# A change to a kernel

A Trainium2 kernel in raw Bass for eight cores. Each change is traced through the code before it is run; then its result is given, and at the end why.

## The inputs

From the reference program:

~~~python
kernel_name = 'mk_conv_seq_d2_conv_nchw512_594d44'
~~~

The reference program's inputs, by name, type and shape, before any split over the cores:

~~~text
x: float32 [8, 512, 32, 32]
L0_conv_w_qkv: float32 [1536, 512]
L0_conv_w_proj: float32 [512, 512]
L0_conv_gamma: float32 [512]
L0_conv_beta: float32 [512]
L1_conv_norm_w: float32 [512]
L1_conv_norm_b: float32 [512]
L1_conv_qkv_w: float32 [1536, 512]
L1_conv_qkv_b: float32 [1536]
L1_conv_proj_w: float32 [512, 512]
L1_conv_proj_b: float32 [512]
~~~

## The kernel

This version passes the check below. Parts that the changes do not touch are left out, as marked.

~~~python
import math
from contextlib import ExitStack
import concourse.bass as bass
import concourse.mybir as mybir
import numpy as np
F32 = mybir.dt.float32
F16 = mybir.dt.float16
ALU = mybir.AluOpType
ACT = mybir.ActivationFunctionType
AX = mybir.AxisListType
CORES = 8
LAYERS = 2
P = 128
HALF = 64
COLS = 512
GROUP = 64
EPS = 1e-5
WEIGHT_SCALE = 16.0
SHIFT_UNIT = 1024.0
HEADROOM = 256.0
# ... lines 21 to 29 stand in the diff
V_SLOTS = ((16, 25), (16, 30), (18, 30))
LAST_V_SLOTS = (0, 5)
PART_SLOTS = (13, 28)
# ... lines 33 to 39 stand in the diff
QKV, PROJ = "qkv", "proj"
WEIGHT_SETS = (((0, 0), (QKV, 0, 2), (18, 20, 22, 24)), ((0, 1), (QKV, 0, 3), (3, 5, 7, 9)),
               ((0, 1), (QKV, 1, 0), (20, 22, 24, 26)), ((0, 2), (PROJ, 0), (4, 6, 22, 24)),
               ((0, 2), (QKV, 1, 1), (8, 10, 18, 20)), ((0, 3), (QKV, 1, 2), (7, 9, 11, 13)),
               ((1, 0), (QKV, 1, 3), (18, 20, 22, 24)), ((1, 2), (PROJ, 1), (4, 6, 22, 24)))
def spread(pieces, first, last):
    slots = last + 1 - first
    return {first + n: (-(-pieces * n // slots), -(-pieces * (n + 1) // slots)) for n in range(slots)}
def build_program():
    C, N = 512, 1024
    CT = C // P
    PAIRS = CT
    MT = N // P
    NH = N // COLS
    QT = COLS // P
    PW = 3 * P
    ATT = PAIRS * SLOTS
    UNITS = ATT // MT
    RING = 4
    EXP_SCALE = float(HALF) ** -0.5 / WEIGHT_SCALE ** 2
    UNSCALE = 1.0 / WEIGHT_SCALE ** 2
    SHIFT_BONUS = math.log(HEADROOM) / EXP_SCALE / SHIFT_UNIT
    VW, VL = 136, 72
    assert (MT, NH, 2 * NH * MT) == (8, 2, SLOTS)
    nc = bass.Bass("TRN2", target_bir_lowering=False)
    x = nc.dram_tensor("x", (C, N), F32, kind="ExternalInput").ap()
    w_qkv = [nc.dram_tensor(f"w_qkv{n}", (C, 3 * C), F32, kind="ExternalInput").ap() for n in range(LAYERS)]
    w_proj = [nc.dram_tensor(f"w_proj{n}", (C, C), F32, kind="ExternalInput").ap() for n in range(LAYERS)]
    params_dram = nc.dram_tensor("channel_params", (P, 8 * CT), F32, kind="ExternalInput").ap()
    out = nc.dram_tensor("out", (C, N), F32, kind="ExternalOutput").ap()
    items = []
    for L in range(LAYERS):
        items += [("v", L, 0, 1)]
        for p in range(PAIRS):
            if p < PAIRS - 1:
                items += [("qk", L, p + 1, k) for k in range(4)]
            else:
                items += [("v", L, p, 1)]
            if p:
                items += [("turn", L, p - 1, half) for half in range(NH)]
            if p < PAIRS - 1:
                items += [("v", L, p + 1, half) for half in range(2 if p < PAIRS - 2 else 1)]
            if p == PAIRS - 1:
                items += [("part", L, ot, nh) for ot in range(CT) for nh in range(NH)]
        items += [("turn", L, PAIRS - 1, half) for half in range(NH)]
        items += [("final", L, ot, nh) for ot in range(CT) for nh in range(NH)]
    INDEX = {item: n for n, item in enumerate(items)}
    DVE_FREES = {item: n for n, item in enumerate(i for i in items if i[0] != "part")}
    ACT_FREES = {item: n for n, item in enumerate(i for i in items if i[0] == "part")}
    HIGHS = {item: n for n, item in enumerate(i for i in items if i[0] in ("qk", "v", "turn"))}
# ... lines 90 to 121 stand in the diff
                if n % 3 == 2:
                    evict[QK_FIRST[p] + n + 1].append(("qk", p + 1, n // 3))
        if p:
            for half, t in enumerate(TURN_SLOTS[p]):
                evict[t + 1].append(("turn", p - 1, half))
        def deal(its, size, first, last):
            pieces = [(it, k) for it in its for k in range(size)]
            for t, (k0, k1) in spread(len(pieces), first, last).items():
                parts = {}
                for it, k in pieces[k0:k1]:
                    parts.setdefault(it, []).append(k)
                for it, ks in parts.items():
                    products[t].append((it, ks[0], ks[-1] + 1))
                    if ks[-1] + 1 == size:
                        evict[t + 1].append(it)
        if p < PAIRS - 1:
            deal([("v", p + 1, half) for half in range(2 if p < PAIRS - 2 else 1)], 4 * 3 * CT, *V_SLOTS[p])
        if p == PAIRS - 1:
            deal([("v", p, 1)], 4 * 3 * CT, *LAST_V_SLOTS)
            deal([("part", ot, nh) for ot in range(CT) for nh in range(NH)], 3 * (CT - 1), *PART_SLOTS)
        return maxes, products, evict
    SIDE = [side_slots(p) for p in range(PAIRS)]
    def of_layer(L, it):
        return (it[0], L, *it[1:])
    Q0, Q1, K0, K1 = ("q", 0), ("q", 1), ("k", 0), ("k", 1)
# ... lines 147 to 158 left out
    with ExitStack() as ctx:
        def sb(name, shape, dt):
            return ctx.enter_context(nc.sbuf_tensor(name, shape, dt))
        def bank(name):
            return ctx.enter_context(nc.psum_tensor(name, [P, COLS], F32))
        def sem(name):
            return ctx.enter_context(nc.semaphore(name))
# ... lines 166 to 170 left out
        x_hi = sb("x_hi", [P, CT, N], F16)
        x_lo = sb("x_lo", [P, CT, N], F16)
        q_a = sb("q_a", [P, 2, 2, N], F16)
        q_b = sb("q_b", [P, 2, 2, N], F16)
        k_a = sb("k_a", [P, 2, 2, N], F16)
        k_b = sb("k_b", [P, 2, 2, N], F16)
        v = sb("v", [P, 2, MT, 2, VW], F16)
        p_f32 = sb("p_f32", [P, RING, 2 * COLS], F32)
        p_hi = sb("p_hi", [P, 2, MT, COLS], F16)
        p_lo = sb("p_lo", [P, 2, MT, COLS], F16)
        h_f32 = xy = p_f32
        assert (RING, 2 * COLS) == (CT, N)
        o_pair = sb("o_pair", [P, MT, P], F32)
        o_hi = sb("o_hi", [P, CT, N], F16)
        o_lo = sb("o_lo", [P, CT, N], F16)
        o_hi_f32, o_lo_f32 = (t[:, :, :].rearrange("p c n -> p (c n)").bitcast(F32) for t in (o_hi, o_lo))
        open_whole = {it: o_hi_f32[:, n * COLS:(n + 1) * COLS] for n, it in enumerate((Q0, Q1, K0, K1))}
        open_whole["v"] = o_lo_f32[:, 0:COLS]
        y = sb("y", [P, CT, N], F32)
        squares = p_lo[:, :, :, :].rearrange("p b (t c) n -> p (b t) (c n)", c=N // COLS)
        rows_ident = sb("rows_ident", [P, MT + P], F32)
        row_max, ident, full_rows = rows_ident[:, 0:MT], rows_ident[:, MT:MT + P], rows_ident[:, 0:P]
        group_mean = sb("group_mean", [P, P], F32)
        params = sb("params", [P, 8 * CT], F32)
        no_bias = sb("no_bias", [P, 1], F32)
# ... lines 196 to 202 stand in the diff
        sums1 = sb("sums1", [P, 2, CT], F32)
        x_sums = sb("x_sums", [P, 2, CT], F32)
        xy_sum = sb("xy_sum", [P, CT], F32)
        y_sum, plain, plain_sq, cross = (sb(name, [P, CT], F32) for name in ("y_sum", "plain", "plain_sq", "cross"))
        mean = [sb(f"mean{n}", [P, 2, CT], F32) for n in range(2)]
        square = [sb(f"square{n}", [P, CT], F32) for n in range(2)]
        var = [sb(f"var{n}", [P, CT], F32) for n in range(2)]
        rstd = [sb(f"rstd{n}", [P, CT], F32) for n in range(2)]
        norm_a = [sb(f"norm_a{n}", [P, CT], F32) for n in range(2)]
        norm_b = [sb(f"norm_b{n}", [P, CT], F32) for n in range(2)]
        tmp = [sb(f"tmp{n}", [P, CT], F32) for n in range(2)]
        delta = sb("delta", [P, CT], F32)
# ... lines 215 to 221 stand in the diff
        x_loaded = [sem(f"x_loaded{k}") for k in range(CT)]
        w_loaded = [sem(f"w_loaded{k}") for k in range(CT)]
        pair_loaded = [sem(f"pair_loaded{p}") for p in range(1, PAIRS)]
        next_loaded = [sem(f"next_loaded{n}") for n in range(2)]
        proj_loaded, params_loaded = sem("proj_loaded"), sem("params_loaded")
        const_step, const_ready, params_ready = sem("const_step"), sem("const_ready"), sem("params_ready")
        w_high, w_low, x_high, x_low = sem("w_high"), sem("w_low"), sem("x_high"), sem("x_low")
        x_low_pool = sem("x_low_pool")
        open_made, open_act, open_low, open_rest = sem("open_made"), sem("open_act"), sem("open_low"), sem("open_rest")
        g_made, g_high, g_free, g_free_act = sem("g_made"), sem("g_high"), sem("g_free"), sem("g_free_act")
# ... lines 232 to 238 stand in the diff
        o_made, o_recip, o_read = sem("o_made"), sem("o_recip"), sem("o_read")
        links = sem("links")
        y_made, x1_made, h_made = sem("y_made"), sem("x1_made"), sem("h_made")
        squared, x_squared, x_summed = sem("squared"), sem("x_squared"), sem("x_summed")
        xy_made, xy_summed, xy_own = sem("xy_made"), sem("xy_summed"), sem("xy_own")
        sums_ready = sem("sums_ready")
        mean_made = [sem(f"mean_made{n}") for n in range(2)]
        var_ready = [sem(f"var_ready{n}") for n in range(2)]
        rstd_ready = [sem(f"rstd_ready{n}") for n in range(2)]
        norm_ready = sem("norm_ready")
        out_ready, stored = sem("out_ready"), sem("stored")
        block = ctx.enter_context(nc.Block())
        def own(h):
            return slice(h * HALF, (h + 1) * HALF)
        def shift_row(h):
            return HALF if h == 0 else 0
        def half_cols(nh):
            return slice(nh * COLS, (nh + 1) * COLS)
        def bank_of(item):
            return g_bank[INDEX[item] % 2]
        def free(item):
            return (g_free_act, ACT_FREES[item] + 1) if item[0] == "part" else (g_free, DVE_FREES[item] + 1)
        def stage(L, p):
            if L or p < 2:
                return w_in[:, p % 2, :, :]
            return y[:, :, :].rearrange("p a n -> p (a n)")[:, (p - 2) * CT * PW:(p - 1) * CT * PW]\
                .rearrange("p (k n) -> p k n", k=CT)
        def pair_cols(p):
            return slice(p * PW, (p + 1) * PW)
        def proj_cols(ot):
            return slice(3 * C + ot * P, 3 * C + (ot + 1) * P)
        def qkv_cols(p, which):
            return slice(p * PW + which * P, p * PW + (which + 1) * P)
        def bias(L, column, rows=slice(0, P)):
            return qkv_bias[rows, column:column + 1] if L else no_bias[rows, :]
# ... lines 274 to 280 left out
        def open_part(it):
            return "qk".index(it[0]), it[1]
        @block.sync
        def _(sp):
            def copy_q(L, p, h):
                sp.dma_start(q_a[own(1 - h), p % 2, h, :], q_a[own(h), p % 2, h, :]).then_inc(q_copied[h], 16)
            def copy_k(L, p, h):
                sp.dma_start(k_b[own(h), p % 2, h, :], k_a[own(h), p % 2, h, :]).then_inc(k_copied[h], 16)
            def place_shift(L, p, h, part=None):
                n = MAX_INDEX[("shift", L, p, h, part or 0)]
                sp.wait_ge(max_read, n + 1)
                r, (t0, t1), slot = shift_row(h), (0, MT), h
                if part is not None:
                    t0, t1, slot = part * QT, (part + 1) * QT, 2 * part
                row = q_b[r:r + 1, p % 2, h, t0 * P:t1 * P].rearrange("o (a n) -> o a n", a=t1 - t0)
                done = late_shift_placed if part == 1 else shift_placed[h]
# ... lines 297 to 303 left out
            def load_proj(L, part):
                if part or L:
                    sp.wait_ge(w_low, W_DONE[(PROJ, L if part else L - 1), 1 if part else CT - 1])
                k = 2 * part
# ... lines 308 to 313 left out
            def attend(L):
                for p in range(PAIRS):
                    if p < PAIRS - 1:
                        sp.wait_ge(g_high, HIGHS[("qk", L, p + 1, 1)] + 1)
# ... lines 318 to 320 left out
                    if p < PAIRS - 1:
                        sp.wait_ge(g_high, HIGHS[("qk", L, p + 1, 3)] + 1)
# ... lines 323 to 333 left out
                    if p < PAIRS - 1:
# ... lines 335 to 339 left out
            for p in range(1, PAIRS):
# ... lines 341 to 347 left out
            for n in range(CT * NH):
                ot, nh = n // NH, n % NH
                sp.wait_ge(out_ready, n + 1)
                sp.dma_start(out[ot * P:(ot + 1) * P, half_cols(nh)], y[:, ot, half_cols(nh)]).then_inc(stored, 16)
            sp.wait_ge(stored, 16 * CT * NH)
        @block.gpsimd
        def _(pool):
# ... lines 355 to 363 left out
            step(pool.memset(row_max, 0.0))
            step(pool.memset(group_mean[:, :], 0.0))
            for g in range(P // GROUP):
                area = slice(g * GROUP, (g + 1) * GROUP)
# ... lines 368 to 384 left out
            def open_layer(L):
                for n, it in enumerate(open_rests):
# ... lines 387 to 391 left out
                    if it == "v":
                        ins = pool.tensor_tensor(v[:, 0, 0:QT, :, VL:VL + HALF],
                                                 open_whole["v"].rearrange("p (m h d) -> p m h d", m=QT, h=2),
                                                 v[:, 0, 0:QT, :, 0:HALF], ALU.subtract)
                    else:
                        (which, nh), h = open_part(what), it[1]
                        upper, lower, rows = ((q_a, q_b, own(h)), (k_a, k_a, own(1 - h)))[which]
                        ins = pool.tensor_tensor(lower[rows, 0, h, half_cols(nh)], open_whole[what][own(h), :],
                                                 upper[own(h), 0, h, half_cols(nh)], ALU.subtract)
# ... lines 401 to 424 left out
        def _(pe):
# ... lines 426 to 428 left out
            def v_terms(p, mt):
                rows, terms = slice(mt * P, (mt + 1) * P), []
                for k in range(CT):
                    wh, wl = w_hi[:, k, qkv_cols(p, 2)], w_lo[:, k, qkv_cols(p, 2)]
                    terms += [(x_hi[:, k, rows], wh), (x_hi[:, k, rows], wl), (x_lo[:, k, rows], wh)]
                return terms
            def proj_terms(ot, nh, c0, c1):
                cols, terms = half_cols(nh), []
                for c in range(c0, c1):
                    wh, wl = w_hi[:, c, proj_cols(ot)], w_lo[:, c, proj_cols(ot)]
                    terms += [(wh, o_hi[:, c, cols]), (wh, o_lo[:, c, cols]), (wl, o_hi[:, c, cols])]
                return terms
            def claim(item):
                n = INDEX[item]
                if n >= 2:
                    pe.wait_ge(*free(items[n - 2]))
            def products(item, k0=0, k1=None):
                what, L, a, b = item
                g = bank_of(item)
                areas = [g[:, :]]
                if what == "qk":
                    terms = [t for k in range(CT) for t in qkv_terms(a, b // 2, k, half_cols(b % 2))]
                elif what == "v":
                    terms = [t for j in range(4) for t in v_terms(a, 4 * b + j)]
                    areas = [g[:, j * P:(j + 1) * P] for j in range(4)]
                else:
                    terms = proj_terms(a, b, *((0, CT - 1) if what == "part" else (CT - 1, CT)))
                run = len(terms) // len(areas)
                k1 = len(terms) if k1 is None else k1
                if k0 == 0:
                    claim(item)
                for k in range(k0, k1):
                    last = pe.matmul(areas[k // run], *terms[k], start=(k % run == 0), stop=(k % run == run - 1))
                if k1 == len(terms):
                    last.then_inc(g_made, 1)
# ... lines 464 to 480 stand in the diff
                pe.wait_ge(o_read, L * UNITS + 4 * p + 3 + half)
                g = bank_of(item)
                for j in range(QT):
                    last = pe.transpose(g[:, j * P:(j + 1) * P], o_pair[:, half * QT + j, :], ident[:, :])
                last.then_inc(g_made, 1)
            def scores(L, T):
                p, h, nh, mt = T // SLOTS, (T % SLOTS) // (NH * MT), (T // MT) % NH, T % MT
                st, s, G = p % 2, s_bank[T % 2], L * ATT + T
                if T == 0:
                    pe.wait_ge(open_low, (L + 1) * LOWS)
                if T == 1:
                    pe.wait_ge(open_act, (L + 1) * ACTS)
                if G >= 2:
                    pe.wait_ge(p_made, G - 1)
                if T % (NH * MT) == 0:
                    pe.wait_ge(shift_placed[h], 16 * (L * PAIRS + p + 1))
                for g, t in ((0, 0), (1, 0 if p else QK_FIRST[0] - 1)):
                    if T % SLOTS == t:
                        pe.wait_ge(q_copied[g], 16 * (L * PAIRS + p + 1))
                        pe.wait_ge(k_copied[g], 16 * (L * PAIRS + p + 1))
                if T == MT:
                    pe.wait_ge(late_shift_placed, 16 * (L + 1))
                    pe.wait_ge(open_rest, L * RESTS + OPEN_REST[(Q1, 0)] + 1)
                if T == NH * MT:
                    pe.wait_ge(open_rest, (L + 1) * RESTS)
                keys = slice(mt * P, (mt + 1) * P)
                pe.matmul(s[:, :], k_a[:, st, h, keys], q_a[:, st, h, half_cols(nh)], start=True, stop=False)
                pe.matmul(s[:, :], k_b[:, st, h, keys], q_b[:, st, h, half_cols(nh)], start=False, stop=True)\
                    .then_inc(s_made, 1)
            def weighted_sum(L, u, q):
                p, h, buf = u // 4, (u // 2) % 2, u % 2
                st, o, U = p % 2, o_bank[buf], L * UNITS + u
                if q == 0:
# ... lines 514 to 518 left out
                    if u % 4 == 0:
                        pe.wait_ge(*free(("v", L, p, 1)))
                c = q * (HALF + 1)
                for mt in range(MT):
# ... lines 523 to 525 left out
                    last = pe.matmul(o[:, c:c + HALF + 1], lo, v[:, st, mt, h, 0:HALF + 1], start=False,
                                     stop=(mt == MT - 1))
                if q == QT - 1:
                    last.then_inc(o_made, 1)
            def last_sum(L, mt):
                p, u = PAIRS - 1, UNITS - 1
# ... lines 532 to 538 left out
                for q in range(QT):
                    c, first, last = q * (HALF + 1), mt == 0 and q == 0, mt == MT - 1 and q == QT - 1
                    hi, lo = p_hi[:, buf, mt, q * P:(q + 1) * P], p_lo[:, buf, mt, q * P:(q + 1) * P]
                    pe.matmul(o[:, c:c + HALF + 1], hi, v[:, st, mt, h, 0:HALF + 1], start=first, stop=False,
                              skip_group_check=True)
                    pe.matmul(o[:, c:c + HALF], hi, v[:, st, mt, h, VL:VL + HALF], start=False, stop=False,
                              skip_group_check=True)
                    ins = pe.matmul(o[:, c:c + HALF + 1], lo, v[:, st, mt, h, 0:HALF + 1], start=False, stop=last,
                                    skip_group_check=True)
                if mt == MT - 1:
                    ins.then_inc(o_made, 1)
            def open_products(L, it, k):
                which, nh = open_part(it)
                terms = qkv_terms(0, which, k, half_cols(nh))
                for n, term in enumerate(terms):
                    last = pe.matmul(open_bank[it][:, :], *term, start=(k == 0 and n == 0),
                                     stop=(k == CT - 1 and n == len(terms) - 1))
                if k == CT - 1:
                    last.then_inc(open_made, 1)
            def open_layer(L):
                for k in range(CT):
                    pe.wait_ge(w_low, W_DONE[(QKV, L, 0), k])
                    pe.wait_ge(*x_split(L, k))
                    if k == 0 and L:
                        pe.wait_ge(o_read, L * UNITS)
                        pe.wait_ge(*free(("final", L - 1, CT - 1, NH - 1)))
                    for it in (Q0, K0, K1):
                        open_products(L, it, k)
                pe.wait_ge(open_act, L * ACTS + OPEN_ACT[("high", K1, 0)] + 1)
                if L:
                    pe.wait_ge(p_made, L * ATT)
# ... lines 570 to 576 stand in the diff
                        if k < done:
                            continue
                        c, done = k // run, k + 1
                        last = pe.matmul(open_bank["v"][:, c * P:(c + 1) * P], *terms[k], start=(k % run == 0),
                                         stop=(k % run == run - 1))
                last.then_inc(open_made, 1)
                pe.wait_ge(open_act, L * ACTS + OPEN_ACT[("whole", K1)] + 1)
                pe.wait_ge(open_low, (L + 1) * LOWS)
                size = len(terms)
                products(("v", L, 0, 1), 0, size // 2)
# ... lines 587 to 595 stand in the diff
                for p in range(PAIRS):
                    maxes, side, _ = SIDE[p]
                    for t in range(SLOTS):
# ... lines 599 to 608 stand in the diff
                            turn(L, p - 1, TURN_SLOTS[p].index(t))
                        for it, k0, k1 in side[t]:
                            if it == ("qk", 1, 0) and k0 == 0 and L == 0:
                                pe.wait_ge(const_ready, 2)
                            if it[0] == "qk" and it[2] == 0 and k0 == 0:
                                pe.wait_ge(w_low, W_DONE[(QKV, L, it[1]), CT - 1])
                            if it == ("part", 0, 0) and k0 == 0:
                                pe.wait_ge(w_low, W_DONE[(PROJ, L), CT - 1])
                                pe.wait_ge(*free(("turn", L, PAIRS - 2, 1)))
                            products(of_layer(L, it), k0, k1)
                        if T % MT in SUM_SLOTS and T >= MT:
                            weighted_sum(L, T // MT - 1, SUM_SLOTS[T % MT])
                        if p == PAIRS - 1:
                            for mt in LAST_SUM_SLOTS.get(t, ()):
                                last_sum(L, mt)
            def close(L):
                turn(L, PAIRS - 1, 0)
                for mt in range(1 + max(LAST_SUM_SLOTS[SLOTS - 1]), MT):
                    last_sum(L, mt)
                turn(L, PAIRS - 1, 1)
            def final(L, ot):
                for nh in range(NH):
                    if ot == 0:
                        pe.wait_ge(*free(("turn", L, PAIRS - 1, nh)))
                    products(("final", L, ot, nh))
            def group_means(n):
                if n == 0:
# ... lines 636 to 642 stand in the diff
                ins.then_inc(mean_made[n], 1)
            open_layer(0)
            attend(0)
# ... lines 646 to 652 stand in the diff
            attend(1)
            close(1)
            for ot in range(CT):
                final(1, ot)
        @block.scalar
        def _(act):
            def weights_high(name, k):
                target, source = weight_parts(name, k, w_hi)
                act.activation(target, source, ACT.Copy, scale=WEIGHT_SCALE).then_inc(w_high, 1)
            def later_weights(name, k):
                if name[0] == PROJ:
                    act.wait_ge(proj_loaded, 16 * (2 * name[1] + k // 2 + 1))
                elif name[1] == 0:
                    act.wait_ge(pair_loaded[name[2] - 1], 16)
                else:
                    act.wait_ge(next_loaded[name[2] % 2], 16 * (name[2] // 2 + 1))
                    act.wait_ge(g_made, INDEX[("v", 0, name[2], 1)] + 1)
                weights_high(name, k)
            def open_layer(L):
                for n, (what, it, *h) in enumerate(open_acts):
                    if L == 0 and n in OPEN_WEIGHT_ACTS:
                        later_weights((QKV, 0, 1), OPEN_WEIGHT_ACTS[n])
                    act.wait_ge(open_made, L * len(OPEN_MADE) + OPEN_MADE[it] + 1)
                    source = open_bank[it]
                    if it == "v":
                        target = open_whole["v"] if what == "whole" else v[:, 0, 0:QT, :, 0:HALF]
                        if what == "high":
                            source = source[:, :].rearrange("p (m h d) -> p m h d", m=QT, h=2)
                        else:
                            source = source[:, :]
                        ins = act.activation(target, source, ACT.Copy)
                    else:
                        which, nh = open_part(it)
                        rows = own(h[0]) if h else slice(0, P) if it == Q1 else own(1)
                        target = (q_a, k_a)[which][rows, 0, h[0], half_cols(nh)] if h else open_whole[it][rows, :]
                        ins = act.activation(target, source[rows, :], ACT.Identity, bias=bias(L, which * CT, rows))
                    ins.then_inc(open_act, 1)
                evict(("v", L, 0, 1))
            def evict(item):
                what, L, a, b = item
                act.wait_ge(g_made, INDEX[item] + 1)
                g, cols = bank_of(item), half_cols(b % 2)
                if what == "qk":
                    which, st = b // 2, a % 2
                    for h in range(2):
                        last = act.activation((q_a, k_a)[which][own(h), st, h, cols], g[own(h), :], ACT.Identity,
                                              bias=bias(L, which * CT + a, own(h)))
                    last.then_inc(g_high, 1)
# ... lines 701 to 710 left out
            def exps(L, T):
                u, j, G = T // MT, T // 2, L * ATT + T
                U, s = L * UNITS + u, s_bank[T % 2]
                act.wait_ge(s_made, G + 1)
                if T % MT == 0 and U >= 2:
                    act.wait_ge(o_made, U - 1)
                if T % 2 == 0 and j >= RING:
                    act.wait_ge(p_rest, L * POOL_RESTS + j - RING + 1)
                act.activation(p_f32[:, j % RING, half_cols(T % 2)], s[:, :], ACT.Exp, scale=EXP_SCALE)
                act.activation(p_hi[:, u % 2, T % MT, :], s[:, :], ACT.Exp, scale=EXP_SCALE).then_inc(p_made, 1)
# ... lines 721 to 723 left out
            def attend(L):
                for p in range(PAIRS):
# ... lines 726 to 734 left out
            def close(L):
                evict(("turn", L, PAIRS - 1, 0))
                evict(("turn", L, PAIRS - 1, 1))
# ... lines 738 to 773 left out
        def _(dve):
            def weights_low(name, k):
                high, source = weight_parts(name, k, w_hi)
                target, _ = weight_parts(name, k, w_lo)
                dve.wait_ge(w_high, W_DONE[name, k])
                dve.scalar_tensor_tensor(out=target, in0=source, scalar=WEIGHT_SCALE, in1=high, op0=ALU.mult,
                                         op1=ALU.subtract).then_inc(w_low, 1)
            def qk_low(L, p, which, nh, h, source):
                upper, lower, rows = ((q_a, q_b, own(h)), (k_a, k_a, own(1 - h)))[which]
                c, cols = which * CT + p, half_cols(nh)
                return dve.scalar_tensor_tensor(out=lower[rows, p % 2, h, cols], in0=source[own(h), :],
                                                scalar=bias(L, c, own(h)), in1=upper[own(h), p % 2, h, cols],
                                                op0=ALU.add, op1=ALU.subtract)
            def v_low(p, half, source):
                return dve.tensor_tensor(v[:, p % 2, 4 * half:4 * half + 4, :, VL:VL + HALF],
                                         source[:, :].rearrange("p (m h d) -> p m h d", m=4, h=2),
                                         v[:, p % 2, 4 * half:4 * half + 4, :, 0:HALF], ALU.subtract)
            def evict(item):
                what, L, a, b = item
                g, cols = bank_of(item), half_cols(b % 2)
                if what == "part":
                    if L:
                        dve.wait_ge(g_free_act, ACT_FREES[item] + 1)
                        dve.tensor_tensor(y[:, a, cols], y[:, a, cols], x_f32[:, a, cols], ALU.add).then_inc(y_made, 1)
                    return
                dve.wait_ge(g_high, HIGHS[item] + 1)
                if what == "qk":
                    for h in range(2):
                        last = qk_low(L, a, b // 2, b % 2, h, g)
                elif what == "v":
                    last = v_low(a, b, g)
                else:
                    last = dve.scalar_tensor_tensor(out=o_lo[:, a, cols], in0=g[:, :], scalar=bias(L, 2 * CT + a),
                                                    in1=o_hi[:, a, cols], op0=ALU.add, op1=ALU.subtract)
                last.then_inc(g_free, 1)
            def read_maximum(item):
# ... lines 810 to 830 stand in the diff
                if u % 4 == 0 and U:
                    dve.wait_ge(g_made, INDEX[("turn", L, p - 1, 1) if p else ("turn", L - 1, PAIRS - 1, 1)] + 1)
                o = o_bank[u % 2][:, 0:QT * (HALF + 1)].rearrange("p (q d) -> p q d", d=HALF + 1)
                dve.reciprocal(recip[:, u % 2, :], o[:, :, HALF]).then_inc(o_recip, 1)
                dve.wait_ge(o_recip, U + 1)
                dve.tensor_tensor(o_pair[:, nh * QT:(nh + 1) * QT, own(h)], o[:, :, 0:HALF],
                                  recip[:, u % 2, :].unsqueeze(2).to_broadcast([P, QT, HALF]), ALU.mult)\
                    .then_inc(o_read, 1)
            def open_layer(L):
# ... lines 840 to 865 stand in the diff
                            divide(L, T // MT - 2)
                        for it in evictions[t]:
                            evict(of_layer(L, it))
                        if L == 0 and p == X_SUM_PAIR and t in X_SUM_SLOTS:
                            k = X_SUM_SLOTS[t]
                            dve.tensor_reduce(x_sums[:, 0, k:k + 1], x_f32[:, k, :], AX.X, ALU.add).then_inc(x_summed, 1)
                        if (L, p, t - 1) in WEIGHTS:
                            weights_low(*WEIGHTS[L, p, t - 1])
            def last_rest(L, T):
                u, j = T // MT, T // 2
                dve.wait_ge(p_made, L * ATT + T + 1)
                dve.tensor_tensor(p_lo[:, u % 2, T % MT, :], p_f32[:, j % RING, half_cols(T % 2)],
                                  p_hi[:, u % 2, T % MT, :], ALU.subtract).then_inc(p_rest_last, 1)
            def close(L):
                last_rest(L, ATT - 2)
                divide(L, UNITS - 2)
                last_rest(L, ATT - 1)
                divide(L, UNITS - 1)
                evict(("turn", L, PAIRS - 1, 0))
                evict(("turn", L, PAIRS - 1, 1))
            chain = [0]
            def link(*steps):
                for ins in steps:
                    ins.then_inc(links, 1)
                chain[0] += len(steps)
                dve.wait_ge(links, chain[0])
            def final(L, ot, nh):
                item, cols = ("final", L, ot, nh), half_cols(nh)
                dve.wait_ge(g_made, INDEX[item] + 1)
                if nh == 0:
                    dve.wait_ge(g_free_act, ACT_FREES[("part", L, ot, 1)] + 1)
                    if L:
                        dve.wait_ge(y_made, CT * NH + NH * (ot + 1))
                if L == 0:
                    ins = dve.scalar_tensor_tensor(out=y[:, ot, cols], in0=bank_of(item)[:, :], scalar=UNSCALE,
                                                   in1=y[:, ot, cols], op0=ALU.mult, op1=ALU.add,
                                                   accum_out=sums0[:, 2 * nh, ot:ot + 1])
                    ins.then_inc(g_free, 1)
                    dve.engine_nop().then_inc(y_made, 1)
                else:
                    ins = dve.scalar_tensor_tensor(out=y[:, ot, cols], in0=bank_of(item)[:, :], scalar=UNSCALE,
                                                   in1=y[:, ot, cols], op0=ALU.mult, op1=ALU.add)
                    ins.then_inc(out_ready, 1)
# ... lines 909 to 915 stand in the diff
                                         op0=ALU.add, op1=ALU.subtract).then_inc(var_ready[n], 1)
            def sum_of_xy(ot):
                dve.wait_ge(y_made, NH * (ot + 1))
                dve.scalar_tensor_tensor(out=squares[:, CT + ot, :], in0=y[:, ot, :], scalar=1.0, in1=x_f32[:, ot, :],
                                         op0=ALU.mult, op1=ALU.mult, accum_out=xy_sum[:, ot:ot + 1])
                dve.engine_nop().then_inc(xy_own, 1)
            def factors0():
                a, off, t = norm_a[0][:, :], norm_b[0][:, :], tmp[0][:, :]
                ys, sv, sq, cr = y_sum[:, :], plain[:, :], plain_sq[:, :], cross[:, :]
                total = sums1[:, 0, :]
                dve.wait_ge(x_squared, CT)
                dve.wait_ge(x_summed, CT)
                dve.wait_ge(xy_summed, CT - 1)
                dve.wait_ge(xy_own, 1)
                dve.wait_ge(y_made, NH * CT)
                dve.wait_ge(rstd_ready[0], 1)
                link(dve.tensor_tensor(a, rstd[0][:, :], gain[0][:, :], ALU.mult),
                     dve.tensor_tensor(ys, sums0[:, 0, :], sums0[:, 2, :], ALU.add))
                link(dve.tensor_tensor(t, mean[0][:, 0, :], a, ALU.mult),
                     dve.tensor_tensor(sv, ys, a, ALU.mult),
                     dve.tensor_tensor(sq, sums0[:, 1, :], a, ALU.mult))
                link(dve.tensor_tensor(off, offset[0][:, :], t, ALU.subtract),
                     dve.tensor_tensor(sv, sv, x_sums[:, 0, :], ALU.add),
                     dve.scalar_tensor_tensor(out=sq, in0=xy_sum[:, :], scalar=2.0, in1=sq, op0=ALU.mult, op1=ALU.add))
                link(dve.scalar_tensor_tensor(out=total, in0=off, scalar=float(N), in1=sv, op0=ALU.mult, op1=ALU.add),
# ... lines 941 to 999 left out
def kernel(x, L0_conv_w_qkv, L0_conv_w_proj, L0_conv_gamma, L0_conv_beta, L1_conv_norm_w, L1_conv_norm_b,
# ... lines 1001 to 1008 left out
    def tiled(a):
        return np.asarray(a).reshape(-1, P).T
    shared = {
        "w_qkv0": by_pair(L0_conv_w_qkv), "w_qkv1": by_pair(L1_conv_qkv_w),
        "w_proj0": np.ascontiguousarray(np.asarray(L0_conv_w_proj).T),
        "w_proj1": np.ascontiguousarray(np.asarray(L1_conv_proj_w).T),
# ... lines 1015 to 1021 left out
~~~

## The check

Each version is built for the chip and then run in the instruction-level simulator with its race detector on. The run must end, and the outputs must be finite and agree with the reference within bounds. A version can fail by a data race, a semaphore race, a deadlock, NaN or inf, wrong values, a read of memory that it has not written, or a refusal by the build. The simulator fills memory that was never written with NaN and refuses most reads of bytes that still belong to an earlier tile. The race detector takes semaphore waits and drains, with what follows from them, as order. Queue order serves between TensorE's matmuls and transposes, except in the row-tile case below; on another engine it does not order a compute instruction's write after an earlier compute instruction's read, whatever the distance. It also counts as data races, when nothing orders them, two engines on one PSUM bank and 32-partition quadrant, reads included; two matmuls from different row tiles of one tiling mode into one bank and quadrant; and two Pool instructions in which different Q7 cores both read or both write the same 16 partitions, the cores being counted from each operand's start partition. A wait on an engine's compute instruction covers its earlier compute instructions. Most reads of SBUF or PSUM bytes last written under another tensor's name are refused, padding included.

## Change 1, to the kernel above

~~~diff
--- before.py
+++ after.py
@@ -21,9 +21,9 @@
 SLOTS = 32
 QK_FIRST = (3, 1, 1)
 OPEN_V_FROM = 2
-OPEN_MAX_SLOTS = (0, 4)
-B_SLOTS = ((5, 12), (1, 12), (0, 12), (0, 10))
-SHIFT_B = (12, 12, 12, 12)
+OPEN_MAX_SLOTS = (0, 2)
+B_SLOTS = ((3, 13), (1, 13), (0, 13), (0, 13))
+SHIFT_B = (13, 13, 13, 13)
 A_SLOTS = ((15, 28), (13, 27), (13, 27))
 SHIFT_A = (28, 28, 27)
 TURN_SLOTS = (None, (14, 16), (13, 15), (10, 11))
@@ -33,7 +33,7 @@
 SUM_SLOTS = {2: 0, 3: 1, 5: 2, 7: 3}
 LAST_SUM_SLOTS = {29: (0,), 30: (1,), 31: (2, 3)}
 OPEN_WEIGHT_ACTS = {8: 0, 9: 1, 10: 2, 12: 3}
-OPEN_WEIGHT_MAXIMA = {1: 0, 3: 1, 5: 2, 7: 3}
+OPEN_WEIGHT_MAXIMA = {0: 0, 1: 1, 2: 2, 3: 3}
 X_SUM_PAIR = 3
 X_SUM_SLOTS = {18: 0, 20: 1, 22: 2, 24: 3}
 X_SQUARE_SLOTS = {13: 0, 17: 1, 21: 2, 25: 3}
@@ -90,32 +90,32 @@
     maxima = []
     for L in range(LAYERS):
         for part in range(2):
-            maxima += [("max", L, 0, 0, nt, mh) for nt in range(part * QT, (part + 1) * QT) for mh in range(2)]
+            maxima += [("max", L, 0, 0, nt) for nt in range(part * QT, (part + 1) * QT)]
             maxima += [("shift", L, 0, 0, part)]
         for p in range(PAIRS):
             for q, h in ((p, 1), (p + 1, 0)):
                 if q < PAIRS:
-                    maxima += [("max", L, q, h, nt, mh) for mh in range(2) for nt in range(MT)] + [("shift", L, q, h, 0)]
+                    maxima += [("max", L, q, h, nt) for nt in range(MT)] + [("shift", L, q, h, 0)]
     MAX_INDEX = {m: n for n, m in enumerate(maxima)}
     SHIFTS = {m: n for n, m in enumerate(m for m in maxima if m[0] == "shift")}
     def side_slots(p):
         looks = p < PAIRS - 1
         maxes = {t: [] for t in range(SLOTS)}
         first, to = B_SLOTS[p]
-        for n in range(2 * MT):
-            maxes[first + n * (to - first) // (2 * MT)].append(("max", p, 1, n % MT, n // MT))
+        for n in range(MT):
+            maxes[first + n * (to - first) // MT].append(("max", p, 1, n))
         maxes[SHIFT_B[p] + 1].append(("shift", p, 1, 0))
         products = {t: [] for t in range(SLOTS)}
         evict = {t: [] for t in range(SLOTS)}
         if p == 0:
             first, to = OPEN_MAX_SLOTS
             for n, t in enumerate(range(first, to)):
-                maxes[t].append(("max", 0, 0, MT - QT // 2 + n // 2, n % 2))
+                maxes[t].append(("max", 0, 0, MT - QT // 2 + n))
             maxes[to + 1].insert(0, ("shift", 0, 0, 1))
         if looks:
             first, to = A_SLOTS[p]
-            for n in range(2 * MT):
-                maxes[first + n * (to - first) // (2 * MT)].append(("max", p + 1, 0, n % MT, n // MT))
+            for n in range(MT):
+                maxes[first + n * (to - first) // MT].append(("max", p + 1, 0, n))
             maxes[SHIFT_A[p] + 1].append(("shift", p + 1, 0, 0))
             for n in range(3 * CT):
                 products[QK_FIRST[p] + n].append((("qk", p + 1, n // 3), 4 * (n % 3), 4 * (n % 3) + 4))
@@ -196,7 +196,6 @@
         qkv_bias, proj_bias = params[:, 0:3 * CT], params[:, 3 * CT:4 * CT]
         gain = (params[:, 4 * CT:5 * CT], params[:, 6 * CT:7 * CT])
         offset = (params[:, 5 * CT:6 * CT], params[:, 7 * CT:8 * CT])
-        maxes = sb("maxes", [P, 2, 2, MT], F32)
         shift_rows = sb("shift_rows", [MT, 3, P], F16)
         recip = sb("recip", [P, 2, QT], F32)
         sums0 = sb("sums0", [P, 3, CT], F32)
@@ -215,7 +214,7 @@
         res_bias = sb("res_bias", [P, CT], F32)
         minus_half = sb("minus_half", [P, CT], F32)
         s_bank = [bank("s_bank0"), bank("s_bank1")]
-        m_bank = [bank("m_bank0"), bank("m_bank1")]
+        m_banks = ctx.enter_context(nc.psum_tensor("m_banks", [P, 2 * COLS], F32))
         o_bank = [bank("o_bank0"), bank("o_bank1")]
         g_bank = [bank("g_bank0"), bank("g_bank1")]
         open_bank = {Q0: o_bank[0], Q1: o_bank[1], K0: g_bank[0], K1: g_bank[1], "v": s_bank[1]}
@@ -232,7 +231,6 @@
         q_copied = [sem(f"q_copied{h}") for h in range(2)]
         k_copied = [sem(f"k_copied{h}") for h in range(2)]
         max_made, max_read = sem("max_made"), sem("max_read")
-        rows_joined = sem("rows_joined")
         shift_placed = [sem("shift_placed0"), sem("shift_placed1")]
         late_shift_placed = sem("late_shift_placed")
         s_made, p_made, p_rest, p_rest_last = sem("s_made"), sem("p_made"), sem("p_rest"), sem("p_rest_last")
@@ -464,17 +462,18 @@
             def maximum(item):
                 what, L, p, h, *rest = item
                 n = MAX_INDEX[item]
-                if n >= 2:
-                    pe.wait_ge(max_read, n - 1)
-                m = m_bank[n % 2]
+                if n:
+                    pe.wait_ge(max_read, n)
+                m = m_banks
                 if what == "shift":
-                    pe.wait_ge(rows_joined, SHIFTS[item] + 1)
                     pe.transpose(m[:, 0:P], full_rows, ident).then_inc(max_made, 1)
                 else:
-                    nt, mh = rest
+                    nt, = rest
                     rows = slice(0, P) if p else own(h)
-                    pe.matmul(m[:, :], q_a[rows, p % 2, h, nt * P:(nt + 1) * P], k_a[rows, p % 2, h, half_cols(mh)],
-                              start=True, stop=True).then_inc(max_made, 1)
+                    for mh in range(2):
+                        last = pe.matmul(m[:, half_cols(mh)], q_a[rows, p % 2, h, nt * P:(nt + 1) * P],
+                                         k_a[rows, p % 2, h, half_cols(mh)], start=True, stop=True)
+                    last.then_inc(max_made, 1)
             def turn(L, p, half):
                 item = ("turn", L, p, half)
                 claim(item)
@@ -570,7 +569,8 @@
                 terms = [t for j in range(QT) for t in v_terms(0, j)]
                 run, done = len(terms) // QT, 0
                 for n in range(2 * QT):
-                    maximum(("max", L, 0, 0, n // 2, n % 2))
+                    if n % 2 == 0:
+                        maximum(("max", L, 0, 0, n // 2))
                     if n < CT:
                         open_products(L, Q1, n)
                     for k in range(len(terms) * max(0, n + 1 - OPEN_V_FROM) // (2 * QT - OPEN_V_FROM)):
@@ -587,9 +587,9 @@
                 pe.wait_ge(const_ready, 1)
                 maximum(("shift", L, 0, 0, 0))
                 pe.wait_ge(open_act, L * ACTS + OPEN_ACT[("high", Q1, 0)] + 1)
-                rest = range(2 * QT, 2 * MT - OPEN_MAX_SLOTS[1])
+                rest = range(QT, MT - OPEN_MAX_SLOTS[1])
                 for n in rest:
-                    maximum(("max", L, 0, 0, n // 2, n % 2))
+                    maximum(("max", L, 0, 0, n))
                     a = size // 2 + (n - rest.start) * (size // 2) // len(rest)
                     products(("v", L, 0, 1), a, size // 2 + (n + 1 - rest.start) * (size // 2) // len(rest))
             def attend(L):
@@ -599,10 +599,8 @@
                         T = p * SLOTS + t
                         scores(L, T)
                         for m in maxes[t]:
-                            if m == ("max", p + 1, 0, 0, 0):
+                            if m == ("max", p + 1, 0, 0):
                                 pe.wait_ge(q_copied[0], 16 * (L * PAIRS + p + 2))
-                                pe.wait_ge(*free(("qk", L, p + 1, 2)))
-                            if m == ("max", p + 1, 0, 0, 1):
                                 pe.wait_ge(*free(("qk", L, p + 1, 3)))
                             maximum(of_layer(L, m))
                         if p and t in TURN_SLOTS[p]:
@@ -636,7 +634,7 @@
                     pe.wait_ge(squared, CT)
                 else:
                     pe.wait_ge(sums_ready, 1)
-                means = m_bank[n][:, 0:2 * CT].rearrange("p (s c) -> p s c", s=2)
+                means = m_banks[:, n * COLS:n * COLS + 2 * CT].rearrange("p (s c) -> p s c", s=2)
                 ins = pe.matmul(means, group_mean[:, :], (sums0, sums1)[n][:, 0:2, :], start=True, stop=bool(n))
                 if n == 0:
                     ins = pe.matmul(means[:, 0, :], group_mean[:, :], sums0[:, 2, :], start=False, stop=True)
@@ -646,7 +644,7 @@
             close(0)
             for ot in range(CT):
                 final(0, ot)
-            pe.wait_ge(max_read, MAX_INDEX[("max", 1, 0, 0, 0, 0)])
+            pe.wait_ge(max_read, MAX_INDEX[("max", 1, 0, 0, 0)])
             for n in range(2):
                 group_means(n)
             open_layer(1)
@@ -810,21 +808,14 @@
                 what, L, p, h, *rest = item
                 n = MAX_INDEX[item]
                 dve.wait_ge(max_made, n + 1)
-                m = m_bank[n % 2]
+                m = m_banks
                 if what == "shift":
                     tiles, slot = (MT, h) if p or h else (QT, 2 * rest[0])
                     dve.tensor_scalar(shift_rows[0:tiles, slot, :], m[0:tiles, 0:P], -1.0 / SHIFT_UNIT, SHIFT_BONUS,
                                       ALU.mult, ALU.add).then_inc(max_read, 1)
                 else:
-                    nt, mh = rest
-                    dve.tensor_reduce(maxes[:, h, mh, nt:nt + 1], m[:, :], AX.X, ALU.max).then_inc(max_read, 1)
-            def join_rows(item):
-                _, L, p, h, part = item
-                t = slice(0, MT) if p or h else slice(part * QT, (part + 1) * QT)
-                target = row_max if p or h else row_max[:, 0:QT]
-                dve.wait_ge(max_read, MAX_INDEX[item])
-                dve.tensor_reduce(target, maxes[:, h, :, t].rearrange("p m t -> p t m"), AX.X, ALU.max)\
-                    .then_inc(rows_joined, 1)
+                    nt = rest[0] if p or h else rest[0] % QT
+                    dve.tensor_reduce(row_max[:, nt:nt + 1], m[:, :], AX.X, ALU.max).then_inc(max_read, 1)
             def divide(L, u):
                 h, nh, U, p = (u // 2) % 2, u % 2, L * UNITS + u, u // 4
                 dve.wait_ge(o_made, U + 1)
@@ -840,26 +831,19 @@
                 for it, h in open_lows:
                     dve.wait_ge(open_act, L * ACTS + OPEN_ACT[("high", it, h)] + 1)
                     qk_low(L, 0, *open_part(it), h, open_bank[it]).then_inc(open_low, 1)
-                for n in range(2 * QT):
-                    read_maximum(("max", L, 0, 0, n // 2, n % 2))
+                for n in range(QT):
+                    read_maximum(("max", L, 0, 0, n))
                     if L == 0 and n in OPEN_WEIGHT_MAXIMA:
                         weights_low((QKV, 0, 1), OPEN_WEIGHT_MAXIMA[n])
-                join_rows(("shift", L, 0, 0, 0))
                 read_maximum(("shift", L, 0, 0, 0))
-                for n in range(2 * QT, 2 * MT - OPEN_MAX_SLOTS[1]):
-                    read_maximum(("max", L, 0, 0, n // 2, n % 2))
+                for n in range(QT, MT - OPEN_MAX_SLOTS[1]):
+                    read_maximum(("max", L, 0, 0, n))
                 evict(("v", L, 0, 1))
             def attend(L):
                 for p in range(PAIRS):
                     maxes_at, _, evictions = SIDE[p]
                     for t in range(SLOTS):
                         T = p * SLOTS + t
-                        if T == OPEN_MAX_SLOTS[1]:
-                            join_rows(("shift", L, 0, 0, 1))
-                        if t == SHIFT_B[p]:
-                            join_rows(("shift", L, p, 1, 0))
-                        if p < PAIRS - 1 and t == SHIFT_A[p]:
-                            join_rows(("shift", L, p + 1, 0, 0))
                         for m in maxes_at[t]:
                             read_maximum(of_layer(L, m))
                         if T % MT == 0 and T >= 2 * MT:
@@ -909,7 +893,7 @@
                     dve.engine_nop().then_inc(g_free, 1)
             def variance(n):
                 dve.wait_ge(mean_made[n], 1)
-                means = m_bank[n][:, 0:2 * CT].rearrange("p (s c) -> p s c", s=2)
+                means = m_banks[:, n * COLS:n * COLS + 2 * CT].rearrange("p (s c) -> p s c", s=2)
                 link(dve.tensor_copy(mean[n][:, :, :], means))
                 link(dve.tensor_tensor(square[n][:, :], mean[n][:, 0, :], mean[n][:, 0, :], ALU.mult))
                 dve.scalar_tensor_tensor(out=var[n][:, :], in0=mean[n][:, 1, :], scalar=EPS, in1=square[n][:, :],
~~~

### Trace

1. Hunks, in order.
 - Constants: `OPEN_MAX_SLOTS` (0,2), `B_SLOTS` starting at 3 or 1 and ending at 13, `SHIFT_B` 13. `A_SLOTS`, `SHIFT_A` and `QK_FIRST` keep their values. `OPEN_WEIGHT_MAXIMA` is keyed 0..3.
 - `maxima`: one item per query tile `nt`, no `mh`; `side_slots` spreads 8 items per head instead of 16.
 - The SBUF tensor `maxes` goes.
 - `m_bank[0..1]` become one `m_banks` [P, 1024] F32.
 - The semaphore `rows_joined` goes.
 - PE `maximum`: waits `max_read >= n`; two matmuls, one increment.
 - PE `open_layer`: maxima only on even n; `rest` is range(4, 6).
 - PE `attend`: the first A maximum now waits on `free(("qk", L, p + 1, 3))`; the wait on qk 2 is gone.
 - `group_means` and `variance` index `m_banks`; the `max_read` wait before them uses the new key.
 - DVE `read_maximum`: reduces 1024 columns into `row_max`; `join_rows` and its calls go; the loops shrink.

2. PSUM space and legality. `m_banks` takes 4096 bytes per partition, as the two old banks did. With s, o and g that is 8 banks. It follows two one-bank tensors, so each half is a whole bank, and `half_cols(mh)` keeps each matmul inside one. Both matmuls have `start=True` in different banks, so neither clears the other's bits. The reduce reads two banks in one instruction, which the Trainium skill's errata page says TRN2 allows.

3. Does DVE overwrite `row_max` while PE transposes it? A shift with index n waits `max_read >= n`, so all earlier reduces have finished. The next maximum waits `max_read >= n+1`, which follows the shift's read and hence its transpose. DVE then waits `max_made` for that maximum. Both directions are ordered. For p = h = 0, `rest[0] % QT` puts tiles 4..7 in columns 0..3, which are the rows the part-1 shift reads.

4. Is the pool's `memset(row_max, 0.0)` ordered before the first reduce? The waits on that path, the pool's steps among them, stand in omitted lines. The old `join_rows` likewise depended on them; nothing printed settles it, so it stays open at low weight.

5. Opening maxima, L = 0. Indices are: tiles 0..3 → 0..3, shift → 4, tiles 4..7 → 5..8, shift → 9. PE issues index 0 at n=0, 1 at n=2, 2 at n=4, 3 at n=6. DVE reads 0, then runs `weights_low(.., 0)`, which waits for ACT at `open_acts` entry 8. PE at n=2 needs `max_read >= 1`, already given. Q1 completes at n=3. PE at n=4 needs `max_read >= 2`, so weight piece 0 must be done; before the change n=4 needed `max_read >= 3`, again after piece 0. At n=6 it needs piece 1, formerly the same. The list `open_acts` is not printed, but the dependence on it has not tightened here. `rest` then issues tiles 4 and 5; tiles 6 and 7 come in slots 0 and 1, with the shift at slot 3.

6. Slot tables, p = 0. B: 3 + n*10//8 gives 3,4,5,6,8,9,10,11, after the part-1 shift inserted first in slot 3. The B shift is at 14. A: 15 + n*13//8 gives 15,16,18,19,21,23,24,26, with its shift at 29. Indices run B 10..17, shift 18, A 19..26, shift 27. The order agrees with `maxima`.

7. The moved wait, p = 0, slot 15. PE meets `("max", 1, 0, 0)` and waits `free(("qk", 0, 1, 3))`. When is that bank freed? `products[QK_FIRST[p] + n]` with QK_FIRST[0] = 3 puts the last piece, n = 11, in slot 14. `evict[QK_FIRST[p] + n + 1]` puts its eviction in slot 15. `DVE_FREES` counts v(0,0,1) as 0 and qk(0,1,0..3) as 1..4, so the wait is `g_free >= 5`. Evictions before slot 15 are v in the opening and qk 0, 1, 2 in slots 6, 9, 12: `g_free` = 4.

8. What does DVE do in slot 15? Its `attend` runs `for m in maxes_at[t]: read_maximum(...)` first, and `for it in evictions[t]: evict(...)` only later in the same trip. `maxes_at[15]` holds `("max", 1, 0, 0)` with index 19, so DVE waits `max_made >= 20`. The 20th increment comes from the very matmul PE has not issued, since PE stands at `g_free >= 5`. The eviction that would supply the fifth increment is behind DVE's wait.

9. Can another engine raise either semaphore? `g_free` gets its qk increment from `last.then_inc(g_free, 1)` in DVE's `evict`; ACT's qk path ends in `g_high`, and `free` chooses the ACT counter for "part" alone. `max_made` is raised only in PE `maximum`. The next v eviction belongs to products from slot 16 on. The circle is closed. The old first item waited on qk 2, evicted in slot 12, and the wait on qk 3 went with item `("max", p + 1, 0, 0, 1)`: n = 8, slot 15 + 8*13//16 = 21. That spacing is what has gone.

10. Next pair, p = 1. A starts at 13 + 0 = 13, while `maxes[SHIFT_B[1] + 1]` is 14. In `maxima` shift (1,1) is index 36 and max (2,0,0) is 37. PE in slot 13 would wait `max_read >= 37` with only reads 0..35 possible, 36 in all, because the shift is issued a slot later. This is a second hang; p = 2 has the same constants. The old `SHIFT_B` of 12 put the shift in slot 13 ahead of A.

11. `group_means`. The wait on `MAX_INDEX[("max", 1, 0, 0, 0)]` counts every layer-0 item, so the banks are drained; `variance` slices the same columns.

12. Weighing. The slot-15 circle between PE (`g_free >= 5`) and DVE (`max_made >= 20`) holds on every schedule, in the first layer's first pair. The order fault of step 10 lies behind it. The open point of step 4 is only possible. The forecast is a deadlock.

Verdict before the run: it deadlocks (chance of passing: 2 in 100).

### Result

The version deadlocked.

~~~text
DeadlockException: Deadlock detected!
simulate(): machine quiescent with 5 timeline(s) still parked — deadlock:
  Core 0: PE waits for DVE, DVE waits for PE.
  Core 0: PE is stuck at I-929 (EventSemaphore, just before kernel.py:474): g_free (Sem129) is 4 and must be >= 5. DVE I-7872 (TensorScalarPtr, kernel.py:782) would add 1, but comes 4 instructions after I-7868, where DVE is stuck; 65 more instructions would add to it.
  Core 0: DVE is stuck at I-7868 (EventSemaphore, just before kernel.py:818): max_made (Sem135) is 19 and must be >= 20. PE I-932 (Matmult, kernel.py:474) would add 1, but comes 3 instructions after I-929, where PE is stuck; 126 more instructions would add to it.
  Core 0: PL is stuck at I-262 (EventSemaphore, just before kernel.py:380): p_made (Sem141) is 16 and must be >= 18. ACT I-6625 (Activation, kernel.py:718) would add 1, but comes 4 instructions after I-6621, where ACT is stuck; 239 more instructions would add to it.
  Core 0: SP is stuck at I-83 (EventSemaphore, just before kernel.py:295): max_read (Sem136) is 19 and must be >= 28. DVE I-7869 (TensorReduce, kernel.py:818) would add 1, but comes 1 instruction after I-7868, where DVE is stuck; 126 more instructions would add to it.
  Core 0: ACT is stuck at I-6621 (EventSemaphore, just before kernel.py:717): s_made (Sem140) is 16 and must be >= 17. PE I-961 (Matmult, kernel.py:507) would add 1, but comes 32 instructions after I-929, where PE is stuck; 239 more instructions would add to it.
~~~

## Trying a fix

Steps 7 and 8 found it: PE at g_free 4 of 5, DVE at max_made 19 of 20. Step 10 adds pairs 1 and 2. Head-A maxima must start after the qk 3 eviction slot (15, 13, 13) and no earlier than shift B's slot 14: 16, 14, 14.

~~~diff
--- before.py
+++ after.py
@@ -25,5 +25,5 @@
 B_SLOTS = ((3, 13), (1, 13), (0, 13), (0, 13))
 SHIFT_B = (13, 13, 13, 13)
-A_SLOTS = ((15, 28), (13, 27), (13, 27))
+A_SLOTS = ((16, 28), (14, 27), (14, 27))
 SHIFT_A = (28, 28, 27)
 TURN_SLOTS = (None, (14, 16), (13, 15), (10, 11))
~~~

DVE now evicts qk 3 a slot before PE needs it, and in slot 14 of pairs 1 and 2 the B shift is appended before the first A maximum, as in maxima. The A maxima end in slots 26, 25 and 25, before their shifts in 29, 29 and 28. Hidden so far are races, chiefly the pool's memset of row_max against DVE's earlier reduces, and left-out waits in SP. Passing is likely. Chance of passing: 82 in 100.

The patched version passed the check.

The run bears out the forecast: both layers finish and no race is reported, so the feared `memset` race did not show. Not run on a chip. The one-line patch cures the fault. It gives up `A_SLOTS` as change 1 had kept it: each head-A series starts one slot later. By the printed code, evicting before `read_maximum` in DVE's `attend` should also break the circle; this was not run, and ACT's side of the eviction rests on left-out lines. Pairs 1 and 2 would still need their shift before A.

## Why change 1 failed

The rule: a wait on an eviction that PE meets ahead of a maximum may stand only in a slot after the one in which DVE evicts, because DVE's `attend` reads the maxima of a slot before it evicts. Change 1 broke it by moving the qk 3 wait to the first A item, while `A_SLOTS` still started in the eviction's own slot. Before the change, the only eviction that the first A item of pair 0 waited on was that of qk 2, in slot 12; the qk 3 wait sat on the `mh` = 1 item in slot 21.

The second rule is that slots follow the numbering of `maxima`. A start of 14 satisfies it with `SHIFT_B` still at 13, since `side_slots` appends the shift before the A items of the same slot.

A chip would hang too (not run): the hang page of the Trainium skill names unsatisfiable semaphore waits as a cause.

The trace in hindsight. The forecast of a deadlock was right, and steps 7 and 8 decided it. Step 1 is false in "starting at 3 or 1": the starts are 3, 1, 0 and 0. On step 11: the changed code waits on `MAX_INDEX[("max", 1, 0, 0, 0)]`, which does count every layer-0 item. Step 10's order fault for pairs 1 and 2 is real by the code, though no run showed it alone, and the patched version removes it. The step missed that PE there meets the qk 3 wait first, the same circle in slot 13. Step 4's `memset` doubt and step 5's `open_acts` rest on omitted lines; the patched version passed with both left as they were.

To carry over. When work items are merged and the merged item inherits the latest of the old waits, check that its slot comes after the slot whose eviction satisfies that wait, given the order in which the consuming engine handles reads and evictions within one slot. Check also that item numbering still matches slot order.
